# A change to a kernel

A Trainium2 kernel in raw Bass. Each change is traced through the code before it is run; then its result is given, and at the end why.

## The inputs

From the reference program:

~~~python
kernel_name = 'mk_gnn_ffn_d1_gnn_r32_d85fd0'
~~~

The reference program's inputs, by name, type and shape:

~~~text
x: float32 [625, 512]
src: int32 [10625]
dst: int32 [10625]
edge_type_8: int32 [10625]
L0_gnn_W_self: float32 [512, 512]
L0_gnn_b_self: float32 [512]
L0_gnn_W_rel: float32 [16, 512, 512]
L0_gnn_b_rel: float32 [16, 512]
L0_ffn_router_w: float32 [16, 512]
L0_ffn_gate_w: float32 [16, 512, 1024]
L0_ffn_up_w: float32 [16, 512, 1024]
L0_ffn_down_w: float32 [16, 1024, 512]
~~~

## The kernel

This version passes the check below. Parts that the changes do not touch are left out, as marked.

~~~python
from contextlib import ExitStack
import concourse.bass as bass
from concourse import mybir
F32 = mybir.dt.float32
F32R = mybir.dt.float32r
F16 = mybir.dt.float16
I32 = mybir.dt.int32
U32 = mybir.dt.uint32
ALU = mybir.AluOpType
ACT = mybir.ActivationFunctionType
AX = mybir.AxisListType
P = 128
N, D = 625, 512
TP, T = 125, 5
KC = D // P
R = 8
E = 10625
EP, EC = 125, 85
ROUND = 3.0 * 2 ** 22
SPANS = ((0, 0, 4, 9), (0, 4, 8, 9), (1, 0, 3, 7), (1, 3, 5, 5), (1, 5, 7, 5), (1, 7, 8, 3))
NTH = [n - [s[0] for s in SPANS].index(d) for n, (d, _, _, _) in enumerate(SPANS)]
BLOCKS = sum(T * c for _, _, _, c in SPANS)
IN_DIR = [sum(T * c for d, _, _, c in SPANS if d == way) for way in range(2)]
BUCKETS = T * len(SPANS)
# ... lines 25 to 31 stand in the diff
WEIGHTS = 2 * R + 1
BIG = 2.0 ** 14
ROWS, PARTS, HOTS, OUTS = 10, 5, 10, 4
BIAS_ROWS, BY_MATMUL = 3, 2
assert BLOCKS % ROWS == 0 and E < BIG
NX, F = 16, 1024
SLOTS = T * P
FC = F // P
MAXOV = (2 * N - NX) // P
TILES = NX + MAXOV
LISTED = TILES + 1
FIXED = 8
AHEAD = 8
GROUPS = NX + FIXED
MAIN = 112
LN_EPS = 1e-5
def build(nc, x, edges, w_self, b_self, w_rel, b_rel, router_w, gate_w, up_w, down_w, out):
    ctx = ExitStack()
    with ctx:
        def sb(name, shape, dt, c=ctx):
            return c.enter_context(nc.sbuf_tensor(name, shape, dt))
        def ps(name, shape, dt, c):
            return c.enter_context(nc.psum_tensor(name, shape, dt))
        def sem(name):
            return ctx.enter_context(nc.semaphore(name))
        h_dram = nc.dram_tensor("h_dram", [1 + 2 * R * N, D], F32).ap()
        token_dram = nc.dram_tensor("token_dram", [N + 1, D], F32).ap()
        share_dram = nc.dram_tensor("share_dram", [N + 1, NX], F32).ap()
        ident = sb("ident", [P, P], F32)
        ones = sb("ones", [P, P], F32)
# ... lines 62 to 68 left out
        meanvar = sb("meanvar", [TP, T, 2], F32)
        rstd = sb("rstd", [TP, T], F32)
        stage_gate = sb("stage_gate", [P, KC, F], F32)
        stage_up = sb("stage_up", [P, KC, F], F32)
        g_hi_sb = sb("g_hi_sb", [P, KC, F], F32R)
        g_lo_sb = sb("g_lo_sb", [P, KC, F], F32R)
        before = sb("before", [TP, TP], F16)
        ones16 = sb("ones16", [TP, TP], F16)
        slot_iota = sb("slot_iota", [TP, P], F16)
        expert_iota = sb("expert_iota", [TP, NX], F32)
        tile_iota = sb("tile_iota", [1, LISTED], F32)
        token_id = sb("token_id", [TP, T], F32)
        spare_row = sb("spare_row", [P, 1], F32)
        chain = {e: sem(f"{e}_chain") for e in ("dve", "act", "pool")}
        consts_ready, bias_cleared = sem("consts_ready"), sem("bias_cleared")
        x_loaded, rest_loaded, edge_loaded, bias_loaded = sem("x_loaded"), sem("rest_loaded"), sem("edge_loaded"), sem("bias_loaded")
        gathered = [sem(f"gathered{i}") for i in range(ROWS)]
        steps, pool_steps = sem("steps"), sem("pool_steps")
        edge_consts, route_consts, spare_cleared = sem("edge_consts"), sem("route_consts"), sem("spare_cleared")
        small_loaded, gate_loaded, x2_stored = sem("small_loaded"), sem("gate_loaded"), sem("x2_stored")
        bias_hi, bias_ready, self_ready = sem("bias_hi"), sem("bias_ready"), sem("self_ready")
        var_ready, root_ready, scale_ready, ln_ready = sem("var_ready"), sem("root_ready"), sem("scale_ready"), sem("ln_ready")
        tr_full, tr_hi, xt_ready = sem("tr_full"), sem("tr_hi"), sem("xt_ready")
        hot_ready, totals_full, totals_ready = sem("hot_ready"), sem("totals_full"), sem("totals_ready")
        ranks_full, ranks_taken, counts_full, round_counted = sem("ranks_full"), sem("ranks_taken"), sem("counts_full"), sem("round_counted")
        marked, carried_in, x2_ready = sem("marked"), sem("carried_in"), sem("x2_ready")
        w_loaded = [sem(f"w_loaded{i}") for i in range(2)]
        w_high, w_low = sem("w_high"), sem("w_low")
        h_full, h_taken, h_biased = sem("h_full"), sem("h_taken"), sem("h_biased")
# ... lines 98 to 103 stand in the diff
        up_loaded, gate_hi, last_hot_ready, self_done = sem("up_loaded"), sem("gate_hi"), sem("last_hot_ready"), sem("self_done")
# ... lines 105 to 111 stand in the diff
        loaded = {k: [sem(f"{k}{i}_loaded") for i in range(2)] for k in "gud"}
        split_seen = sem("split_seen")
        split_hi = {k: sem(f"{k}_hi") for k in "gud"}
        split_lo = {k: sem(f"{k}_lo") for k in "gud"}
        done = {k: sem(f"{k}_done") for k in "gud"}
        ahead_loaded = [sem(f"ahead_loaded{i}") for i in range(2)]
        token_rows_ready, rows_seen, tokens_loaded = sem("token_rows_ready"), sem("rows_seen"), sem("tokens_loaded")
        xt_full, xt_hi_ready, xt_lo_ready = sem("xt_full"), sem("xt_hi_ready"), sem("xt_lo_ready")
        silu_ready, hid_ready = sem("silu_ready"), sem("hid_ready")
        ht_full, ht_hi_ready, ht_lo_ready = sem("ht_full"), sem("ht_hi_ready"), sem("ht_lo_ready")
        y_copied, y_added, all_added = sem("y_copied"), sem("y_added"), sem("all_added")
        out_rows_ready = sem("out_rows_ready")
        shares_ready, shares_stored = sem("shares_ready"), sem("shares_stored")
        early_mask_ready, early_rank_full, early_hot_ready = sem("early_mask_ready"), sem("early_rank_full"), sem("early_hot_ready")
        picked_full, picked_copied = sem("picked_full"), sem("picked_copied")
        early_shares_loaded, shares_loaded = sem("early_shares_loaded"), sem("shares_loaded")
        steps_done = {"dve": 0, "act": 0, "pool": 0}
        def link(name, engine, instruction):
            steps_done[name] += 1
            instruction.then_inc(chain[name], 1)
            engine.wait_ge(chain[name], steps_done[name])
        with ExitStack() as g:
            xt_hi, xt_lo = [a[:, 0:KC * N].rearrange("p (c n) -> p c n", c=KC) for a in (xt_hi_whole, xt_lo_whole)]
            w_nat, wt_hi_sb, wt_lo_sb = [a[:].rearrange("p c f -> p (c f)").rearrange("p (s c d) -> p s c d", s=2, c=KC)
                                         for a in (stage_up, g_hi_sb, g_lo_sb)]
            bias_parts = sb("bias_parts", [P, D], F32R, g)
            x_sb = sb("x_sb", [TP, T, D], F32, g)
            x2_whole = sb("x2_whole", [P, T, D], F32, g)
            x2 = x2_whole[0:TP]
            bias_rows = [x2_whole[:, k] for k in range(BIAS_ROWS)]
# ... lines 142 to 145 left out
            held_before = sb("held_before", [EP, 2, EC], F32, g)
# ... lines 147 to 150 left out
            place_in = sb("place_in", [EP, 2, EC], F32, g)
            held = sb("held", [EP, 2, EC], F32, g)
            first_block = sb("first_block", [EP, 2, EC], F32, g)
            told0 = sb("told0", [EP, 2, EC], F16, g)
            told1 = sb("told1", [EP, 2, EC], F16, g)
            n_rounds = sb("n_rounds", [1, 1], I32, g)
            iota_i = sb("iota_i", [P, P], I32, g)
            edge = sb("edge", [EP, 3, EC], I32, g)
            e_seg, e_type = edge[:, 0:2], edge[:, 2]
            e_tile = sb("e_tile", [EP, 2, EC], F32, g)
            e_first = sb("e_first", [EP, 2, EC], F32, g)
            e_rel = sb("e_rel", [EP, EC], F32, g)
            bucket = sb("bucket", [EP, 2, EC], F32, g)
# ... lines 164 to 167 left out
            rank_part = sb("rank_part", [EP, EC], F32, g)
            totals = sb("totals", [EC, BUCKETS], F16, g)
# ... lines 170 to 174 left out
            temp = sb("temp", [EP, 2, 2, EC], F32, g)
            lane = sb("lane", [EP, 2, EC], F32, g)
            block_at = sb("block_at", [EP, 2, EC], F32, g)
            lane_whole = sb("lane_whole", [P, HOT_SETS, HOT, P], F16, g)
            told_whole = sb("told_whole", [P, HOT_SETS, HOT, 2 * max(IN_DIR)], F16, g)
            lane_hot, told_hot = lane_whole[0:EP], told_whole[0:EP]
# ... lines 181 to 184 left out
            h_whole = sb("h_whole", [P, OUTS, D], F32, g)
            h_sb = h_whole[0:TP]
            rows_sb = sb("rows_sb", [P, ROWS, D], F32, g)
            bucket_hot = rows_sb[0:EP, 0:3].rearrange("p a d -> p (a d)").bitcast(F16)[:, 0:BUCKETS * EC].rearrange("p (b c) -> p b c", b=BUCKETS)
            e_past = rows_sb[0:EP, 3, 0:len(SPANS) * EC].rearrange("p (n c) -> p n c", n=len(SPANS))
            zero_rows = rows_sb[:, 4:6].rearrange("p a d -> p (a d)")[:, 0:D + NX]
            rows_hi = sb("rows_hi", [P, PARTS, D], F32R, g)
            rows_lo = sb("rows_lo", [P, PARTS, D], F32R, g)
            seg_hot = sb("seg_hot", [P, HOTS, TP], F32R, g)
            xt2 = h_whole[:].rearrange("p c d -> p (c d)")[:, 0:2 * KC * TP].rearrange("p (b c n) -> p b c n", b=2, c=KC)
            p_sum = ps("p_sum", [P, T, 512], F32, g)
            p_h = ps("p_h", [P, 2, 512], F32, g)
            p_list = ps("p_list", [P, 512], F32, g)
            p_logits = p_list[0:TP, 0:T * NX].rearrange("p (t e) -> p t e", t=T)
            p_ranks = p_sum[:, 0:3]
            p_totals = [p_list[0:EC, 0:len(range(0, 2 * T))], p_h[0:EC, 1, 0:BUCKETS - 2 * T]]
            p_counts = p_list[0:1, 128:128 + BUCKETS]
            PARTS_OF = ((0, 0, 2), (1, 2, 5), (1, 5, 6))
            IN_WAY = (range(0, 2 * T), range(2 * T, BUCKETS))
            tile_of = [t for _, _, _, c in SPANS for t in range(T) for _ in range(c)]
            span_at = {sum(T * s[3] for s in SPANS[:n]): n for n in range(len(SPANS))}
            last_span = BLOCKS - T * SPANS[-1][3]
            last_in_tile = SPANS[-1][3]
            lasts_in_told = HOT_SETS * HOT * max(IN_DIR) // TP
            def last_hot(b):
                k = b - last_span
                a, k = (last_hots[0], k) if k < lasts_in_told else (last_hots[1], k - lasts_in_told)
                return a[:, k * TP:(k + 1) * TP]
            first_of_tile = [t * SPANS[0][3] for t in range(T)]
            def made(n):
                return (R * SPANS[n][0] + SPANS[n][2]) * T
            at, taken = 0.0, []
            for i in range(PRODUCTS + 1):
                if i > START:
                    at = min(at + PACE, sum(T * s[3] for k, s in enumerate(SPANS) if made(k) <= i - LAG))
                taken.append(int(at))
# ... lines 221 to 228 stand in the diff
                return range(chunked(d, i), chunked(d, i + 1))
            def token_columns(a, t):
                return a[:, :, t * TP:(t + 1) * TP]
            def turned(t):
                return p_sum[:, 3 + t % 2, 0:KC * TP].rearrange("p (c n) -> p c n", c=KC)
            def on_sync(sp):
                def w_load(j):
                    w = w_rel[j] if j < 2 * R else w_self
                    sp.dma_start(w_nat[:, j % 2], w).then_inc(w_loaded[j % 2], 16)
                def store(i):
                    at = 1 + i * TP
                    sp.wait_ge(h_taken, i + 1)
                    sp.dma_start(h_dram[at:at + MAIN, :], h_sb[0:MAIN, i % OUTS]).then_inc(h_stored[i % OUTS], 16)
                    sp.dma_start(h_dram[at + MAIN:at + TP, :], h_sb[MAIN:TP, i % OUTS]).then_inc(h_stored[i % OUTS], 16)
                def bias_load(j):
                    sp.dma_start(bias_rows[j % BIAS_ROWS], b_rel[j:j + 1].to_broadcast([P, D])).then_inc(bias_rows_loaded[j % BIAS_ROWS], 16)
                w_load(0)
                w_load(1)
                bias_load(0)
                bias_load(1)
                sp.wait_ge(route_consts, 1)
                sp.dma_start(h_dram[0:1, :], zero_rows[0:1, 0:D]).then_inc(spare_cleared, 16)
                sp.dma_start(token_dram[0:1, :], zero_rows[0:1, 0:D]).then_inc(spare_cleared, 16)
                sp.dma_start(share_dram[0:1, :], zero_rows[0:1, 0:NX]).then_inc(spare_cleared, 16)
                sp.dma_start(out[N:N + P, :], zero_rows[:, 0:D]).then_inc(spare_cleared, 16)
                sp.dma_start(router_t[:], router_w.rearrange("(c p) e -> p c e", p=P)).then_inc(small_loaded, 16)
                for j in range(2 * R):
                    if j == 2:
                        for i in range(2):
# ... lines 258 to 277 left out
                    sp.dma_start(out[t * TP + MAIN:(t + 1) * TP], x2[MAIN:TP, t]).then_inc(x2_stored, 16)
                sp.wait_ge(up_loaded, 32)
                sp.wait_ge(x2_stored, 32 * T)
            def rounds_of(engine):
                return next(r for r in rounds if r.engine == engine.engine)
            def on_gpsimd(pool, nth_round):
                q = nc.gpsimd
                done = 0
                def then(instruction):
                    nonlocal done
                    done += 1
                    instruction.then_inc(pool_steps, 1)
                    pool.wait_ge(pool_steps, done)
                for n, (d, low, _, c) in enumerate(SPANS):
                    if low == 0:
                        q.memset(held[:, d], float(c * P))
                        i = q.memset(first_block[:, d], 0.0)
                i.then_inc(edge_consts, 1)
                q.memset(zero_rows, 0.0).then_inc(route_consts, 1)
                for n, (_, _, _, c) in enumerate(SPANS):
                    q.memset(per_block[:, 0, n * T:(n + 1) * T], 1 / (c * P))
                    i = q.memset(per_block[:, 1, n * T:(n + 1) * T], (c * P + 1) / 2 / (c * P))
                i.then_inc(edge_consts, 1)
                q.tensor_copy(block_iota[:], iota_i[0:EP, 1:1 + max(IN_DIR)])
                q.tensor_copy(seg_iota[:], iota_i[:, 1:1 + TP])
                q.tensor_copy(slot_iota[:], iota_i[0:TP, 0:P]).then_inc(edge_consts, 1)
                q.iota(token_id_i[:], [[TP, T]], base=1, channel_multiplier=1)
                then(q.iota(spare_row_i[:], [[0, 1]], base=N + 1, channel_multiplier=1))
                q.tensor_copy(token_id[:], token_id_i[:])
                q.tensor_copy(spare_row[:], spare_row_i[:])
# ... lines 308 to 313 stand in the diff
                        pool.wait_ge(rows_ready, SPANS[n][0] + 1)
                        for k in range(OUTS):
                            pool.wait_ge(h_stored[k], 32 * len(range(k, made(n), OUTS)))
                    if b >= ROWS:
                        pool.wait_ge(part_lo if b - ROWS < last_span else block_done, b - ROWS + 1)
                    q.indirect_dma_start(rows_sb[:, b % ROWS], None, h_dram[0:1 + made(n) * TP],
                                         bass.IndirectOffsetOnAxis(ap=row_of[:, b:b + 1].bitcast(U32), axis=0)
                                         ).then_inc(gathered[b % ROWS], 16)
                q.tensor_scalar(trip[:], trip[:], 1.0, None, ALU.add).then_inc(gathers_issued, 1)
                pool.wait_ge(gathers_issued, 1)
                pool.wait_ge(round_counted, 1)
                pool.reg_load(rounds_of(pool), n_rounds[0:1, 0:1])
            def on_vector(dve, nth_round):
                v = nc.vector
                done = 0
                def then(instruction):
                    nonlocal done
                    done += 1
                    instruction.then_inc(steps, 1)
                    dve.wait_ge(steps, done)
                def tiles():
                    dve.wait_ge(edge_loaded, 16)
                    then(v.tensor_scalar(e_tile[:], e_seg, (TP - 1) / 2, 1 / TP, ALU.subtract, ALU.mult))
                    then(v.tensor_scalar(e_tile[:], e_tile[:], ROUND, None, ALU.add))
                    v.tensor_scalar(e_tile[:], e_tile[:], ROUND, None, ALU.subtract)
                def buckets_of(d):
                    in_way = [n for n, s in enumerate(SPANS) if s[0] == d]
                    for n in in_way[1:]:
                        i = v.tensor_scalar(e_past[:, n], e_type, float(SPANS[n][1]), None, ALU.is_ge)
                    then(i)
                    for n in in_way[1:]:
                        below = e_tile[:, d] if n == in_way[1] else bucket[:, d]
                        then(v.scalar_tensor_tensor(bucket[:, d], e_past[:, n], float(T), below, ALU.mult, ALU.add))
                def bucket_hots(d):
                    n_b = len(IN_WAY[d])
                    v.tensor_tensor(bucket_hot[:, IN_WAY[d].start:IN_WAY[d].stop], bucket[:, d].unsqueeze(1).to_broadcast([EP, n_b, EC]),
                                    bucket_iota[:, 0:n_b].unsqueeze(2).to_broadcast([EP, n_b, EC]), ALU.is_equal).then_inc(hot_ready, 1)
# ... lines 351 to 353 left out
                def told_of(d):
                    told = (told0, told1)[d]
                    dve.wait_ge(edge_consts, 1)
                    if d == 0:
                        v.tensor_scalar(e_rel[:], e_type, float(P), None, ALU.mult)
                    i = v.scalar_tensor_tensor(e_in[:, d], e_tile[:, d], -float(TP), e_seg[:, d], ALU.mult, ALU.add)
                    in_way = [n for n, s in enumerate(SPANS) if s[0] == d]
                    for n in in_way[1:]:
                        c, c0 = SPANS[n][3], SPANS[n - 1][3]
                        i = v.scalar_tensor_tensor(first_block[:, d], e_past[:, n], float(T * c0), first_block[:, d], ALU.mult, ALU.add)
                        if c != c0:
                            i = v.scalar_tensor_tensor(held[:, d], e_past[:, n], float(P * (c - c0)), held[:, d], ALU.mult, ALU.add)
# ... lines 366 to 369 left out
                    v.scalar_tensor_tensor(told[:, 1], e_in[:, d], float(1 + P * R * d), e_rel[:], ALU.add, ALU.add)
                    v.tensor_scalar(held_before[:, d], held[:, d], trip[0:EP, 0:1], None, ALU.mult)
                    then(v.tensor_tensor(e_first[:, d], e_tile[:, d], held[:, d], ALU.mult))
                    then(v.scalar_tensor_tensor(first_block[:, d], e_first[:, d], 1 / P, first_block[:, d], ALU.mult, ALU.add))
# ... lines 374 to 377 left out
                def scales(t):
                    dve.wait_ge(root_ready, t + 1)
                    then(v.reciprocal(rstd[:, t:t + 1], rstd[:, t:t + 1]))
                    v.tensor_scalar(shift[:, t:t + 1], meanvar[:, t, 0:1], -1.0, rstd[:, t:t + 1],
                                    ALU.mult, ALU.mult).then_inc(scale_ready, 1)
# ... lines 383 to 386 left out
                def ranks(k):
                    d, n, past = PARTS_OF[k]
                    dve.wait_ge(ranks_full, k + 1)
                    into = rank_part[:] if k == 2 else place_in[:, d]
                    v.tensor_reduce(into, p_ranks[0:EP, 0:past - n, 0:T * EC].rearrange("p n (b c) -> p c n b", b=T),
                                    AX.XY, ALU.max).then_inc(ranks_taken, 1)
                def round_count():
                    dve.wait_ge(edge_consts, 2)
                    then(v.tensor_tensor(crow[:], crow[:], per_block[:, 0], ALU.mult))
                    then(v.tensor_tensor(crow[:], crow[:], per_block[:, 1], ALU.subtract))
                    then(v.tensor_scalar(crow[:], crow[:], ROUND, None, ALU.add))
                    then(v.tensor_scalar(crow[:], crow[:], ROUND, None, ALU.subtract))
                    then(v.tensor_reduce(crow[:, 0:1], crow[:], AX.X, ALU.max))
                    v.tensor_scalar(n_rounds[:], crow[:, 0:1], 0.0, 1.0, ALU.max, ALU.add).then_inc(round_counted, 1)
                def w_rest(j, dc):
                    dve.wait_ge(w_high, KC * j + dc + 1)
                    if j == 2 * R:
                        v.scalar_tensor_tensor(wt_lo_sb[:, 1 - j % 2, dc], w_nat[:, j % 2, dc], first[:, 0:1], wt_hi_sb[:, 1 - j % 2, dc].bitcast(F32),
                                               ALU.mult, ALU.subtract).then_inc(w_low, 1)
                        return
                    v.tensor_tensor(wt_lo_sb[:, 1 - j % 2, dc], w_nat[:, j % 2, dc], wt_hi_sb[:, 1 - j % 2, dc].bitcast(F32),
                                    ALU.subtract).then_inc(w_low, 1)
                def gate_low(k):
                    at = slice(k % 2 * D, k % 2 * D + D)
                    dve.wait_ge(gate_hi, k + 1)
                    v.tensor_tensor(g_lo_sb[:, k // 2, at], stage_gate[:, k // 2, at], g_hi_sb[:, k // 2, at].bitcast(F32), ALU.subtract)
                def places(d):
                    place, here, nth = place_in[:, d], temp[:, 0, d], temp[:, 1, d]
                    then(v.scalar_tensor_tensor(place, place, BIG, held_before[:, d], ALU.subtract, ALU.subtract))
                    v.tensor_tensor(here, place, held[:, d], ALU.is_lt)
                    then(v.tensor_scalar(nth, place, (P - 1) / 2, 1 / P, ALU.subtract, ALU.mult))
# ... lines 418 to 431 stand in the diff
                    if k == HOT - 1:
                        i.then_inc(list_hot, 1)
                def read_list(d):
                    wide, at = IN_DIR[d], IN_DIR[0] * d
                    node, rel_seg, rel = p_list[:, 0:wide], p_list[:, wide:2 * wide], rel_of[:, 0:wide]
                    dve.wait_ge(list_taken, (EC // HOT) * (d + 1))
                    then(v.tensor_scalar(rel, rel_seg, (P - 1) / 2, 1 / P, ALU.subtract, ALU.mult))
                    then(v.tensor_scalar(rel, rel, ROUND, None, ALU.add))
                    then(v.tensor_scalar(rel, rel, ROUND, None, ALU.subtract))
                    v.scalar_tensor_tensor(seg_of[:, at:at + wide], rel, -float(P), rel_seg, ALU.mult, ALU.add)
                    v.scalar_tensor_tensor(row_of[:, at:at + wide], rel, float(N), node, ALU.mult, ALU.add).then_inc(rows_ready, 1)
                    dve.wait_ge(rows_ready, d + 1)
                def message(b):
                    if b >= HOTS:
                        dve.wait_ge(block_done, b - HOTS + 1)
                    v.tensor_scalar(seg_hot[:, b % HOTS], seg_iota[:], seg_of[:, b:b + 1], None, ALU.is_equal)
                    dve.wait_ge(part_hi, b + 1)
                    if b >= PARTS:
                        dve.wait_ge(block_done, b - PARTS + 1)
                    v.tensor_tensor(rows_lo[:, b % PARTS], rows_sb[:, b % ROWS], rows_hi[:, b % PARTS].bitcast(F32),
                                    ALU.subtract).then_inc(part_lo, 1)
                def new_tokens(t):
                    dve.wait_ge(block_done, last_span + (t + 1) * last_in_tile)
                    v.scalar_tensor_tensor(x2[:, t], p_sum[0:TP, t], 0.0, x_sb[:, t], ALU.max, ALU.add).then_inc(x2_ready, 1)
                    dve.wait_ge(x2_ready, t + 1)
                    then(v.bn_stats(stats[:, t], x2[:, t]))
                    then(v.bn_aggr(meanvar[:, t], stats[:, t]))
                    v.tensor_scalar(rstd[:, t:t + 1], meanvar[:, t, 1:2], LN_EPS, None, ALU.add).then_inc(var2_ready, 1)
                    dve.wait_ge(root2_ready, t + 1)
                    then(v.reciprocal(rstd[:, t:t + 1], rstd[:, t:t + 1]))
                    v.tensor_scalar(shift[:, t:t + 1], meanvar[:, t, 0:1], -1.0, rstd[:, t:t + 1],
                                    ALU.mult, ALU.mult).then_inc(scale2_ready, 1)
# ... lines 464 to 482 left out
                v.tensor_tensor(bias_parts[LOW:LOW + BIASES], bias_f[LOW:LOW + BIASES], bias_parts[LOW:LOW + BIASES].bitcast(F32),
                                ALU.subtract).then_inc(bias_ready, 1)
                dve.wait_ge(rest_loaded, 32)
                normal(2)
                scales(2)
                low_columns(1)
                totals_of(1)
                ranks(0)
                normal(3)
                scales(3)
                low_columns(2)
                normal(4)
                scales(4)
                told_of(0)
                low_columns(3)
                dve.wait_ge(ranks_taken, 1)
                places(0)
                for dc in range(KC):
                    w_rest(1, dc)
                low_columns(4)
                dve.wait_ge(edge_consts, 3)
                for i in range(PRODUCTS):
                    j, t = i // T, i % T
                    if j and t:
                        w_rest(j + 1, t - 1)
                    if i == 3:
                        ranks(1)
                        dve.wait_ge(counts_full, 1)
                        v.tensor_copy(crow[:], p_counts)
                    if i == 5:
                        ranks(2)
                        dve.wait_ge(ranks_taken, 3)
                        then(v.tensor_tensor(place_in[:, 1], place_in[:, 1], rank_part[:], ALU.max))
                    if i == 20:
                        told_of(1)
                        then(v.tensor_scalar(first[:], trip[:], 0.0, None, ALU.is_equal))
                        v.tensor_tensor(select_self[:], select[:, 2 * R:2 * R + 1].bitcast(F32), first[:], ALU.mult).then_inc(self_ready, 1)
                    if i == 21:
                        places(1)
                    for d in range(2):
                        for c in range(columns(d, i), columns(d, i + 1)):
                            column(d, c)
                        if columns(d, i - 1) < EC and columns(d, i) == EC:
                            read_list(d)
                            if d == 0:
                                round_count()
                    for b in range(due(i), due(i + 1)):
                        message(b)
                    if LAST_HOTS <= i < LAST_HOTS + BLOCKS - last_span:
                        b = last_span + i - LAST_HOTS
                        v.tensor_scalar(last_hot(b), seg_iota[:], seg_of[:, b:b + 1], None, ALU.is_equal).then_inc(last_hot_ready, 1)
                for b in range(due(PRODUCTS), last_span):
                    message(b)
                for k in range(2 * KC):
                    gate_low(k)
                for t in range(T):
                    new_tokens(t)
                    if t:
                        token_lows(t - 1)
                token_lows(T - 1)
                dve.reg_load(rounds_of(dve), n_rounds[0:1, 0:1])
                dve.wait_ge(logits_full, T)
                v.tensor_copy(logits[:], p_logits)
            def on_scalar(act, nth_round):
                s = nc.scalar
                def turned_high(t):
                    act.wait_ge(tr_full, t + 1)
                    s.copy(token_columns(xt_hi, t), turned(t)).then_inc(tr_hi, 1)
                def scaled(t):
                    act.wait_ge(scale_ready, t + 1)
                    s.activation(xn[:, t], x_sb[:, t], ACT.Identity, bias=shift[:, t:t + 1], scale=rstd[:, t:t + 1]).then_inc(ln_ready, 1)
# ... lines 554 to 561 left out
                def take(i):
                    act.wait_ge(h_full, i + 1)
                    if i >= OUTS:
                        act.wait_ge(h_stored[i % OUTS], 32 * (i // OUTS))
                    s.copy(h_sb[:, i % OUTS], p_h[0:TP, i % 2]).then_inc(h_taken, 1)
                    if i + 2 < PRODUCTS:
                        bias_in(i + 2)
                def bias_in(i):
                    j = i // T
                    if i == BY_MATMUL or i % T == 0:
                        act.wait_ge(bias_rows_loaded[j % BIAS_ROWS], 16 * (j // BIAS_ROWS + 1))
                    act.wait_ge(h_taken, i - 1)
                    s.copy(p_h[0:TP, i % 2], bias_rows[j % BIAS_ROWS][0:TP]).then_inc(h_biased, 1)
# ... lines 575 to 655 left out
            def on_tensor(pe, nth_round):
# ... lines 657 to 664 left out
                def ranks(k):
# ... lines 666 to 668 left out
                    for s in range(n, past):
                        in_span = bucket_hot[:, T * s:T * (s + 1)].rearrange("p b c -> p (b c)")
                        m.matmul(p_ranks[0:EP, s - n, 0:T * EC], before[:], in_span, start=True, stop=False)
                        m.matmul(p_ranks[0:EP, s - n, 0:T * EC], big16[:], in_span, start=False, stop=False)
                        for b in range(T):
                            i = m.matmul(p_ranks[0:EP, s - n, b * EC:(b + 1) * EC],
                                         totals[:, T * s + b:T * s + b + 1].to_broadcast([EC, EP]), before[0:EC, 0:EC],
# ... lines 676 to 682 left out
                def bias(o, j, stop):
                    chosen = select[:, j:j + 1] if j < 2 * R else select_self[:]
                    return m.matmul(o, chosen.to_broadcast([P, TP]), bias_parts[:], start=False, stop=stop, skip_group_check=not stop)
                def product(i):
                    j, at = i // T, slice((i % T) * TP, (i % T + 1) * TP)
                    by_matmul = i < BY_MATMUL
                    if not by_matmul:
                        pe.wait_ge(h_biased, i - BY_MATMUL + 1)
                    if j == 0:
                        pe.wait_ge(xt_ready, i + 1)
                    o = p_h[0:TP, i % 2]
                    for dc in range(KC):
                        if i % T == 0:
                            pe.wait_ge(w_low, KC * j + dc + 1)
                        m.matmul(o, xt_hi[:, dc, at], wt_hi_sb[:, 1 - j % 2, dc], start=(by_matmul and dc == 0), stop=False, skip_group_check=True)
                        m.matmul(o, xt_hi[:, dc, at], wt_lo_sb[:, 1 - j % 2, dc], start=False, stop=False, skip_group_check=True)
                        last = m.matmul(o, xt_lo[:, dc, at], wt_hi_sb[:, 1 - j % 2, dc], start=False, stop=False,
                                        skip_group_check=True)
                    if i == 0:
                        pe.wait_ge(bias_ready, 1)
                    if by_matmul:
                        last = bias(o, j, False)
                    last.then_inc(h_full, 1)
                def mark(t):
                    if t == 0:
                        pe.wait_ge(ranks_taken, 3)
                        pe.wait_ge(xt_ready, T)
                    m.matmul(p_sum[0:TP, t], select[:, 0:1].to_broadcast([P, TP]), bias_parts[:],
                             start=True, stop=False, skip_group_check=True).then_inc(marked, 1)
# ... lines 712 to 717 stand in the diff
                        c = n * HOT + k
                        i = m.matmul(p_list[:, 0:wide], lane_hot[:, nth % HOT_SETS, k], told_hot[:, nth % HOT_SETS, k, 0:wide],
                                     start=(c == 0), stop=(c == EC - 1))
                    i.then_inc(list_taken, 1)
                def message(b):
                    o = p_sum[0:TP, tile_of[b]]
                    pe.wait_ge(part_lo, b + 1)
                    if b in first_of_tile:
                        pe.wait_ge(carried_in, tile_of[b] + 1)
                    m.matmul(o, seg_hot[:, b % HOTS], rows_hi[:, b % PARTS], start=False, stop=False, skip_group_check=True)
                    m.matmul(o, seg_hot[:, b % HOTS], rows_lo[:, b % PARTS], start=False, stop=False, skip_group_check=True).then_inc(block_done, 1)
                def last_message(b):
                    pe.wait_ge(last_hot_ready, b - last_span + 1)
                    pe.wait_ge(gathered[b % ROWS], nth_round * (16 * BLOCKS // ROWS) + 16 * (b // ROWS + 1))
                    m.matmul(p_sum[0:TP, tile_of[b]], last_hot(b), rows_sb[:, b % ROWS], start=False, skip_group_check=True,
                             stop=((b - last_span + 1) % last_in_tile == 0)).then_inc(block_done, 1)
                def turn(t):
                    pe.wait_ge(ln2_ready, t + 1)
                    if t >= 2:
                        pe.wait_ge(x2_copied, t - 1)
                    else:
                        pe.wait_ge(h_taken, PRODUCTS - 1 + t)
                    for dc in range(KC):
                        i = m.transpose(p_h[:, t % 2, dc * TP:(dc + 1) * TP], xn[:, t, dc * P:(dc + 1) * P], ident[0:TP, 0:TP])
                    i.then_inc(x2_full, 1)
                def token_logits(t):
                    pe.wait_ge(x2_copied, t + 1)
                    for dc in range(KC):
                        i = m.matmul(p_logits[:, t], xt2[:, t % 2, dc], router_t[:, dc], start=(dc == 0), stop=(dc == KC - 1))
# ... lines 747 to 765 left out
                for i in range(PRODUCTS):
# ... lines 767 to 773 left out
                    if i == 2:
                        ranks(1)
                        m.matmul(p_counts, ones16[0:EC, 0:1], totals[:], start=True, stop=True).then_inc(counts_full, 1)
# ... lines 777 to 804 left out
            with nc.Block() as block:
# ... lines 806 to 816 left out
                def _(pool):
# ... lines 818 to 823 left out
                    q.affine_select(out=ident[:], in_=ones[:], compare_op=ALU.is_equal, fill=0.0, base=0,
# ... lines 825 to 830 left out
                    q.tensor_scalar(big16[:], ident[0:EP, 0:EP], BIG, None, ALU.mult).then_inc(consts_ready, 1)
# ... lines 832 to 838 left out
            with nc.Fori(0, rounds) as nth_round:
# ... lines 840 to 855 left out
                nc.all_engine_barrier(sems_to_clear=round_sems)
        w_dram = {"g": gate_w, "u": up_w, "d": down_w}
        with ExitStack() as g:
# ... lines 859 to 897 left out
            place = sb("place", [TP, 2, T], F32, g)
# ... lines 899 to 931 left out
            with ExitStack() as f:
# ... lines 933 to 1046 left out
                def _(dve):
# ... lines 1048 to 1057 left out
                    def hidden(e):
                        dve.wait_ge(done["u"], e + 1)
                        for i in range(2):
                            dve.wait_ge(silu_ready, 2 * e + i + 1)
                            v.tensor_tensor(hid[:, i * 512:(i + 1) * 512], silu[:, i * 512:(i + 1) * 512], p_up[:, i * 512:(i + 1) * 512],
                                            ALU.mult).then_inc(hid_ready, 1)
# ... lines 1064 to 1080 left out
                    def early_hots():
                        dve.wait_ge(early_rank_full, 1)
                        dve.wait_ge(early_mask_ready, 1)
                        link("dve", dve, v.scalar_tensor_tensor(early_place[:], p_early.rearrange("p (t e) -> p t e", t=T), 1.0, early_mask[:], ALU.add, ALU.mult))
                        for e in range(2):
                            for t in range(T):
                                i = v.tensor_scalar(early_hot[e][:, t], slot_iota[:], 1.0, early_place[:, t, e:e + 1], ALU.add, ALU.is_equal)
                                i.then_inc(early_hot_ready, 1)
                    def choose(c):
# ... lines 1090 to 1092 left out
                        link("dve", dve, v.scalar_tensor_tensor(cand[:], cand[:], float(NX), iota, ALU.mult, ALU.add))
                        link("dve", dve, v.tensor_reduce(choice[:, c], cand[:], AX.X, ALU.min))
                        link("dve", dve, v.tensor_tensor(hot[:, c], iota, wide(choice[:, c]), ALU.is_equal))
                        if c == 0:
                            link("dve", dve, v.scalar_tensor_tensor(rest, hot[:, 0], -3.0e38, logits[:], ALU.mult, ALU.add))
                    def chosen():
                        v.tensor_tensor(mask[:, 0:T], hot[:, 0], hot[:, 1], ALU.add).then_inc(mask_ready, 1)
                        v.tensor_tensor(gap[:], best[:, 1], best[:, 0], ALU.subtract).then_inc(gap_ready, 1)
                        for c in range(2):
                            v.tensor_tensor(named[:, c], hot[:, c], wide(token_id[:]), ALU.mult)
                    def places():
                        dve.wait_ge(rank_full, 1)
                        link("dve", dve, v.tensor_copy(rank[:], p_rank))
                        for c in range(2):
                            i = v.tensor_tensor(picked[:, c], hot[:, c], rank[:, 0:T], ALU.mult)
                        link("dve", dve, i)
                        link("dve", dve, v.tensor_reduce(place[:], picked[:], AX.X, ALU.add))
                        link("dve", dve, v.tensor_scalar(nth_tile[:], place[:], float(P), None, ALU.is_ge))
                        for k in range(2, T):
                            link("dve", dve, v.scalar_tensor_tensor(nth_tile[:], place[:], float(k * P), nth_tile[:], ALU.is_ge, ALU.add))
                        link("dve", dve, v.scalar_tensor_tensor(step[:], nth_tile[:], -float(P), place[:], ALU.mult, ALU.add))
                    def slot_hots():
                        nths, names = nth_tile[:].rearrange("p c t -> p (c t)"), named[:].rearrange("p c t e -> p (c t) e")
                        steps = step[:].rearrange("p c t -> p (c t)")
                        for c in range(2 * T):
                            v.tensor_scalar(slot_hot[:, c], slot_iota[:], steps[:, c:c + 1], None, ALU.is_equal)
                        for j in range(T):
                            i = v.scalar_tensor_tensor(tag[:, :, j], nths.unsqueeze(2).to_broadcast([TP, 2 * T, NX]), float(j), names,
                                                       ALU.is_equal, ALU.mult)
                        i.then_inc(places_ready, 1)
                    def all_shares():
# ... lines 1124 to 1126 left out
                        link("dve", dve, v.tensor_tensor(weight[:, 1], weight[:, 0], gap[:], ALU.mult))
                        for c in range(2):
                            i = v.tensor_tensor(shares[:, c], hot[:, c], wide(weight[:, c]), ALU.mult)
                        link("dve", dve, i)
                        v.tensor_tensor(shares[:, 0], shares[:, 0], shares[:, 1], ALU.add).then_inc(shares_ready, 1)
                    def out_rows():
                        dve.wait_ge(slots_ready, 1)
                        link("dve", dve, v.tensor_scalar(spare[:], slot_rows[:, 0], 0.0, spare_row[:, 0:1], ALU.is_equal, ALU.mult))
                        v.scalar_tensor_tensor(slot_rows[:, 1], slot_rows[:, 0], -1.0, spare[:], ALU.add, ALU.add).then_inc(out_rows_ready, 1)
                    shifts = (1, 2, 4, 8, 16)
                    def list_groups():
                        n_tok, n_extra = rank[:, T], extra[:]
                        v.memset(in_group[:, 0:FIXED], 1.0)
                        link("dve", dve, v.tensor_scalar(n_extra, n_tok, float(P), None, ALU.is_gt))
                        for k in range(2, T):
                            link("dve", dve, v.scalar_tensor_tensor(n_extra, n_tok, float(k * P), n_extra, ALU.is_gt, ALU.add))
# ... lines 1143 to 1151 left out
                    group, begin, within, beyond = [list_f[:, k] for k in range(4)]
                    def list_order():
                        end = upto[:, len(shifts) % 2]
                        ends = end[0:1].unsqueeze(1).to_broadcast([1, LISTED, GROUPS])
                        nth = tile_iota[:].unsqueeze(2).to_broadcast([1, LISTED, GROUPS])
                        link("dve", dve, v.tensor_tensor(le[:, 0], ends, nth, ALU.is_le))
                        link("dve", dve, v.tensor_tensor(le[:, 1], le[:, 0].bitcast(F32), ends, ALU.mult))
                    def list_tiles():
                        end = upto[:, len(shifts) % 2]
                        v.tensor_reduce(group, le[:, 0].bitcast(F32), AX.X, ALU.add)
                        link("dve", dve, v.tensor_reduce(begin, le[:, 1].bitcast(F32), AX.X, ALU.max))
                        v.tensor_scalar(beyond, group, float(NX), None, ALU.is_ge)
                        link("dve", dve, v.tensor_tensor(within, tile_iota[:], begin, ALU.subtract))
                        v.tensor_scalar(tile_kept[:], within, 0.0, None, ALU.is_gt)
                        link("dve", dve, v.scalar_tensor_tensor(group, beyond, -float(NX), group, ALU.mult, ALU.add))
                        link("dve", dve, v.tensor_tensor(within, within, beyond, ALU.add))
                        link("dve", dve, v.tensor_scalar(within, within, float(T - 1), None, ALU.min))
                        v.tensor_copy(tile_expert[:], group)
                        v.scalar_tensor_tensor(tile_column[:], within, float(NX), group, ALU.mult, ALU.add)
                        v.tensor_scalar(later_tiles[:], end[0:1, GROUPS - 1:GROUPS], float(NX), None, ALU.subtract).then_inc(list_ready, 1)
# ... lines 1172 to 1455 left out
def kernel(**inputs):
# ... lines 1457 to 1463 left out
    edges = np.stack([np.asarray(inputs[n]).reshape(EP, EC) for n in ("src", "dst", "edge_type_8")], axis=1)
# ... lines 1465 to 1475 left out
~~~

## The check

Each version is built for the chip and then run in the instruction-level simulator with its race detector on. The run must end, and the outputs must be finite and agree with the reference within bounds. A version can fail by a data race, a semaphore race, a deadlock, NaN or inf, wrong values, a read of memory that it has not written, or a refusal by the build. The simulator fills memory that was never written with NaN and refuses most reads of bytes that still belong to an earlier tile.

## Change 1, to the kernel above

~~~diff
--- before.py
+++ after.py
@@ -25,7 +25,7 @@
 ROUNDS = -(-E // (P * min(c for _, _, _, c in SPANS)))
 PRODUCTS = 2 * R * T
 HOT, HOT_SETS = 5, 3
-LISTS = ((4, 5.5), (24, 3))
+LISTS = (((4, 18, 6.5),), ((19, 23, 5), (23, 38, 1.5), (38, 43, 6), (43, 58, 2)))
 LAG, START, PACE = 3, 22, 3.0
 LAST_HOTS = 56
 LOW, BIASES = 32, 2 * R + 1
@@ -98,6 +98,7 @@
         bias_rows_loaded = [sem(f"bias_rows_loaded{i}") for i in range(BIAS_ROWS)]
         h_stored = [sem(f"h_stored{i}") for i in range(OUTS)]
         list_hot, list_taken, rows_ready = sem("list_hot"), sem("list_taken"), sem("rows_ready")
+        placed, lanes_made = sem("placed"), sem("lanes_made")
         part_hi, part_lo, block_done = sem("part_hi"), sem("part_lo"), sem("block_done")
         var2_ready, root2_ready, ln2_ready = sem("var2_ready"), sem("root2_ready"), sem("ln2_ready")
         scale2_ready, xn_hi_ready = sem("scale2_ready"), sem("xn_hi_ready")
@@ -105,7 +106,7 @@
         gathers_issued = sem("gathers_issued")
         x2_full, x2_copied, logits_full = sem("x2_full"), sem("x2_copied"), sem("logits_full")
         round_sems = range(steps.num, logits_full.num + 1)
-        assert len(round_sems) == 54 + OUTS + BIAS_ROWS
+        assert len(round_sems) == 56 + OUTS + BIAS_ROWS
         ln2_stored, gap_ready, exp_ready = sem("ln2_stored"), sem("gap_ready"), sem("exp_ready")
         mask_ready, rank_full, places_ready = sem("mask_ready"), sem("rank_full"), sem("places_ready")
         slots_full, slots_ready, list_ready = sem("slots_full"), sem("slots_ready"), sem("list_ready")
@@ -221,8 +222,10 @@
             def due(i):
                 return taken[max(i, 0)]
             def columns(d, i):
-                begin, each = LISTS[d]
-                return max(0, min(EC, int(each * (i - begin))))
+                n = 0
+                for begin, end, each in LISTS[d]:
+                    n += each * (max(begin, min(i, end)) - begin)
+                return min(EC, int(n))
             def chunked(d, i):
                 return columns(d, i if columns(d, i) == EC else i - 1) // HOT
             def chunks(d, i):
@@ -308,6 +311,14 @@
                 q.tensor_copy(expert_iota[:], iota_i[0:TP, 0:NX])
                 q.tensor_copy(tile_iota[:], iota_i[0:1, 0:LISTED])
                 pool.wait_ge(spare_cleared, 64)
+                pool.wait_ge(placed, 1)
+                for c in range(EC):
+                    n, k = c // HOT, c % HOT
+                    if k == 0 and n >= HOT_SETS:
+                        pool.wait_ge(list_taken, n - HOT_SETS + 1)
+                    i = q.tensor_scalar(lane_hot[:, n % HOT_SETS, k], slot_iota[:], lane[:, 0, c:c + 1], None, ALU.is_equal)
+                    if k == HOT - 1:
+                        i.then_inc(lanes_made, 1)
                 for b in range(BLOCKS):
                     if b in span_at:
                         n = span_at[b]
@@ -418,14 +429,15 @@
                     then(v.tensor_scalar(nth, nth, ROUND, None, ALU.add))
                     v.tensor_scalar(nth, nth, ROUND, None, ALU.subtract)
                     then(v.scalar_tensor_tensor(here, place, 0.0, here, ALU.is_ge, ALU.mult))
-                    v.scalar_tensor_tensor(lane[:, d], nth, -float(P), place, ALU.mult, ALU.add)
+                    v.scalar_tensor_tensor(lane[:, d], nth, -float(P), place, ALU.mult, ALU.add).then_inc(placed, 1)
                     then(v.scalar_tensor_tensor(nth, nth, 1.0, first_block[:, d], ALU.add, ALU.add))
                     then(v.tensor_tensor(block_at[:, d], nth, here, ALU.mult))
                 def column(d, c):
                     n, k, wide = (EC // HOT) * d + c // HOT, c % HOT, IN_DIR[d]
                     if k == 0 and n >= HOT_SETS:
                         dve.wait_ge(list_taken, n - HOT_SETS + 1)
-                    v.tensor_scalar(lane_hot[:, n % HOT_SETS, k], slot_iota[:], lane[:, d, c:c + 1], None, ALU.is_equal)
+                    if d:
+                        v.tensor_scalar(lane_hot[:, n % HOT_SETS, k], slot_iota[:], lane[:, d, c:c + 1], None, ALU.is_equal)
                     i = v.scalar_tensor_tensor(told_hot[:, n % HOT_SETS, k, 0:2 * wide].rearrange("p (a b) -> p a b", a=2),
                                                block_iota[:, 0:wide].unsqueeze(1).to_broadcast([EP, 2, wide]), block_at[:, d, c:c + 1],
                                                (told0, told1)[d][:, :, c:c + 1].to_broadcast([EP, 2, wide]), ALU.is_equal, ALU.mult)
@@ -513,11 +525,11 @@
                         ranks(2)
                         dve.wait_ge(ranks_taken, 3)
                         then(v.tensor_tensor(place_in[:, 1], place_in[:, 1], rank_part[:], ALU.max))
-                    if i == 20:
+                    if i == 17:
                         told_of(1)
                         then(v.tensor_scalar(first[:], trip[:], 0.0, None, ALU.is_equal))
                         v.tensor_tensor(select_self[:], select[:, 2 * R:2 * R + 1].bitcast(F32), first[:], ALU.mult).then_inc(self_ready, 1)
-                    if i == 21:
+                    if i == 18:
                         places(1)
                     for d in range(2):
                         for c in range(columns(d, i), columns(d, i + 1)):
@@ -712,6 +724,8 @@
                 def list_chunk(d, n):
                     nth, wide = (EC // HOT) * d + n, 2 * IN_DIR[d]
                     pe.wait_ge(list_hot, nth + 1)
+                    if d == 0:
+                        pe.wait_ge(lanes_made, n + 1)
                     if d and n == 0:
                         pe.wait_ge(rows_ready, d)
                     for k in range(HOT):
~~~

### Trace

1. The hunks in order.
 - `LISTS` becomes piecewise and moves the listing schedule of both directions.
 - Two semaphores, `placed` and `lanes_made`, appear after `rows_ready`. The round count goes from 54 to 56.
 - `columns` sums the pieces.
 - GpSimd gains 85 `q.tensor_scalar` writes of `lane_hot` for direction 0, reading `slot_iota` and `lane[:, 0]`.
 - `places` increments `placed`, and `column` writes `lane_hot` only for d=1.
 - `told_of(1)` moves from i=20 to 17, and `places(1)` from 21 to 18.
 - `list_chunk` waits on `lanes_made` for d=0.

2. Schedule, direction 0: int(6.5(i-4)) gives columns(5)=6, (6)=13, (16)=78, (17)=84 and (18)=85 (91 capped). The last columns are written in trip 17, and `read_list(0)` runs at i=18. Direction 1: (20)=5, (23)=20, (37)=41, (38)=42, (39)=48, (40)=54, (41)=60, (42)=66, (43)=72, (48)=82, (49)=84 and (50)=85. `read_list(1)` runs at i=50, before `LAST_HOTS = 56`, and waits for `list_taken` 34. Every list matmul is therefore over before `last_hot` writes.

3. Semaphores. Are both new ones cleared each round? They are created between `steps` and `logits_full`, so `range(steps.num, logits_full.num + 1)` holds them. Two more makes 56, as asserted. `placed` reaches 1 in `places(0)` and 2 in `places(1)`. GpSimd waits for 1. Both increments come from VectorE, a FIFO queue, with `then(...)` waits between them, so only the first can meet that wait. `lanes_made` has GpSimd as its one source and reaches 17. The matmul engine consumes n+1 up to 17, so nothing is left pending at the barrier.

4. GpSimd's reads. `lane[:, 0]` is written by the instruction that now carries `.then_inc(placed, 1)`, an increment on the producer itself. `slot_iota` was written by GpSimd. The Trainium skill, "GPSIMD Engine Reference", warns that consecutive Pool instructions do not order different cores. Here both accesses are on partitions 0 to 124, so each core reads what it wrote itself. Beyond that, `then(q.iota(spare_row_i...))` follows the copy and is waited on before `lane_hot`. The order holds through that line.

5. Operand legality. Input fp16 [125,128], scalar fp32 [125,1], output fp16, everything in SBUF with no PSUM operand. `q.tensor_scalar` is already used on this engine with a multiply. The compare with a per-partition scalar is new there. The Trainium skill does not say it is barred, nor that it is allowed; this stays a small residual risk.

6. Writers of `lane_hot`. GpSimd at n=3 waits for `list_taken` 1, since chunk 0 used set 0. At n=16 (set 1) it waits for 14, so chunk 13 is finished. The handover: `column(1, 0)` has n=17 and set 2, and waits for `list_taken` 15. Chunk 14 needed `lanes_made` 15, so GpSimd's write of set 2 is ordered before VectorE's through the matmul. Chunks 18 and 19 wait for 16 and 17 likewise. `told_hot` keeps its old wait, and `list_hot` is now carried by the `told_hot` write alone for d=0. `list_chunk` waits on both signals, so both operands are covered.

7. Moved `told_of(1)`. It reads `e_past`, which lies in `rows_sb[0:EP, 3]`. Could a gather overwrite it? Gather 3 follows `pool.wait_ge(rows_ready, 1)`, and that increment is in `read_list(0)` at i=18. The moved call runs at i=17, earlier in the VectorE queue and chained by `then`. Its read of `trip` likewise precedes GpSimd's increment of `trip`, which comes after the gathers. `places(1)` runs at 18, before that trip's columns, and needs `place_in[:, 1]`, finished at i=5. It writes the d=1 slices of `place_in`, `lane`, `block_at` and `temp`, disjoint from what GpSimd reads. Columns of d=1 begin at 19. Lines 366 to 369 are left out.

8. Deadlock, direction 0. The matmul engine in trip i issues chunks up to columns(0,i)//5, all made by VectorE in trip i-1 except the final pair. VectorE trip 6 reaches c=15, chunk 3, and needs `list_taken` 1; `chunked(0,6)=1`, so chunk 0 was in trip 5. In trip 17 chunk 16 needs 14; `chunked(0,17)=15`. Chunks 15 and 16 in matmul trip 17 need VectorE trip 17, which needs only those 14. In trip 18 `read_list(0)` waits for 17, given by trip 17. GpSimd's new lines wait only for `placed` and earlier chunks, and its gathers wait for `rows_ready` anyway. No cycle arises.

9. Deadlock, direction 1. Chunk (1,0) falls in trip 20 and waits for `rows_ready` 1 from VectorE trip 18. Rate 6 is the tight part. VectorE trip 40 reaches c=55, local chunk 11, needing 9; the end of trip 39 gives 48//5=9. Trip 42 reaches c=70, needing 12; the end of trip 41 gives 60//5=12. Trip 41 reaches c=65, local chunk 13, needing 11; the end of trip 40 gives only 54//5=10. So VectorE trip 41 leans on matmul trip 41, chunk 10, whose columns 50 to 54 are made by trip 40.

10. Can matmul trip 41 first wait on VectorE trip 41? Messages are the candidate, and their order against the chunks is left out (777 to 804). `taken` rises by 3 from i=23 and stops at 45 at i=37, because made(1)=40 needs i≥43. Hence due(41)=due(42)=45: VectorE makes no message in trip 41, and every earlier `part_lo` precedes it. The product of trip 41 has t=1, so no new `w_low`. No printed wait closes a cycle.

11. Messages of direction 1 start at block 90, needing made(2)=55, hence i≥58, well after `read_list(1)` at 50. `round_count` at 18 uses `crow` from trip 3. `p_counts` in `p_list` is read in trip 3, before the first `list_hot` in trip 4, so chunk 0 cannot overwrite it early.

12. Nothing found fails. The riskiest new access is GpSimd's `lane_hot` write sharing sets with VectorE. It is closed by `pe.wait_ge(lanes_made, n + 1)` together with the `list_taken` waits on both writers. The remaining doubts are the GpSimd compare and the unseen matmul loop lines. The forecast is that the version should pass.

Verdict before the run: it passes the check (chance of passing: 84 in 100).

### Result

The version passed the check. It also gave the right result on a Trainium2 chip.

## Why change 1 passed

A near version read memory that it had not written, or went out of bounds:

~~~text
RuntimeError: Attempt to read data for sbuf tensor lane (id: 61) accessed memory that's uninitialized
~~~

From that version to this one:

~~~diff
--- before.py
+++ after.py
@@ -526,9 +526,9 @@
                         dve.wait_ge(ranks_taken, 3)
                         then(v.tensor_tensor(place_in[:, 1], place_in[:, 1], rank_part[:], ALU.max))
-                    if i == 20:
+                    if i == 17:
                         told_of(1)
                         then(v.tensor_scalar(first[:], trip[:], 0.0, None, ALU.is_equal))
                         v.tensor_tensor(select_self[:], select[:, 2 * R:2 * R + 1].bitcast(F32), first[:], ALU.mult).then_inc(self_ready, 1)
-                    if i == 21:
+                    if i == 18:
                         places(1)
                     for d in range(2):
~~~

The easiest break was the order of producer and first reader for direction 1. `LISTS` now starts direction 1 at 19: columns(1, 19) is 0 and columns(1, 20) is 5, so trip 19 calls `column(1, 0)` to `column(1, 4)`. Each first reads `lane[:, d, c:c + 1]`, then `block_at[:, d, c:c + 1]` and `told1`. Only `places(1)` writes `lane[:, 1]`, and `told_of(1)` must come before it.

`if i == 18:` around `places(1)` puts those writes one trip before the first reader, and `if i == 17:` puts `told_of(1)` before that. The near version differs only in these two conditions, 20 and 21. There VectorE reaches trip 19 in round 0 with `lane[:, 1]` unwritten, and the message names `lane` as uninitialized. The message does not name the instruction; likely it is the `lane_hot` write in `column(1, 0)`. GpSimd's reads are of `lane[:, 0]`, held behind `pool.wait_ge(placed, 1)`.

The deciding rule comes from the code: both calls sit in one VectorE stream, so trip numbers fix which comes first. The message confirms it. In a later round the near version would meet stale values instead (not run).

The trace in hindsight. Step 7 decided it: `places(1)` at 18, columns of direction 1 from 19. Step 12 ranked the shared `lane_hot` sets as riskiest, but the near run shows the `lane` order as a real break.

Step 8 is false in "In trip 17 chunk 16 needs 14". Chunk 16 starts at c=80, and columns(0, 16)=78 with columns(0, 17)=84, so that wait falls in trip 16. Trip 17 writes only c=84 and meets no `list_taken` wait in `column`. chunked(0, 16)=71//5=14, so 14 chunks are issued by the end of matmul trip 15, and no cycle follows. Chunk 15 (columns 75 to 79) is complete after VectorE trip 16, so of step 8's "final pair" only chunk 16 needs VectorE trip 17. Step 11 is one trip late in "hence i≥58": due(57)=90 and due(58)=93, so VectorE makes messages 90 to 92 in trip 57, which is still after `read_list(1)` at 50.

The pass settles step 5's doubt for this GpSimd compare, on the chip too, and shows that the left-out lines in step 10 hold no blocking wait in these runs.

To carry over. When a change moves the first trip of a consumer in an unrolled schedule, compute that trip from the new table and check that every producer of its operands is called in an earlier trip, or earlier in the same one.
